# A change to a kernel

A Trainium2 kernel in raw Bass. Each change is traced through the code before it is run; then its result is given, and at the end why.

## The inputs

The reference program's inputs, by name, type and shape:

~~~text
x: float32 [8, 256, 144]
cond_1152: float32 [8, 144]
L0_cond_W_qkv: float32 [144, 432]
L0_cond_b_qkv: float32 [432]
L0_cond_W_proj: float32 [144, 144]
L0_cond_b_proj: float32 [144]
L0_cond_W_fc1: float32 [144, 576]
L0_cond_b_fc1: float32 [576]
L0_cond_W_fc2: float32 [576, 144]
L0_cond_b_fc2: float32 [144]
L0_cond_W_ada: float32 [144, 864]
L0_cond_b_ada: float32 [864]
L1_cond_P: float32 [144, 64]
L1_cond_W: float32 [2016, 144]
L1_cond_b: float32 [2016]
~~~

## The kernel

This version passes the check below. Parts that the changes do not touch are left out, as marked.

~~~python
from contextlib import ExitStack
import concourse.bass as bass
from concourse import mybir
F32 = mybir.dt.float32
BF16 = mybir.dt.bfloat16
ACT = mybir.ActivationFunctionType
ALU = mybir.AluOpType
AX = mybir.AxisListType
def cond_seq_program(nc, x, cond, w_qkv, b_qkv, w_proj, b_proj, w_fc1, b_fc1, w_fc2, b_fc2,
                     w_ada, b_ada, p_mat, w_rot, b_rot, out):
    B, L, C = x.shape
    H = 16
    D = C // H
# ... lines 14 to 16 left out
    LT = L // 128
# ... lines 18 to 23 left out
    SR = 6 * CB + 3
# ... lines 25 to 27 left out
    SQUARINGS = 14
    BP = B // 2
# ... lines 30 to 34 left out
    with ctx:
# ... lines 36 to 85 left out
        ef = sb("ef", [2 * R, BP, 2, 2 * R])
# ... lines 87 to 123 left out
        hrest = sb("hrest", [128, LT, 2, CB])
        hTa = sb("hTa", [128, 2, L])
        hTr = sb("hTr", [SR, 2, L], BF16)
# ... lines 127 to 129 left out
        qs = sb("qs", [128, 2, H, L], BF16)
        ks = sb("ks", [128, 2, H, L], BF16)
        ve = sb("ve", [128, 2, LT, H, 32])
        nm = sb("nm", [128, LT, H])
        nmb = sb("nmb", [128, LT, 2, H], BF16)
        nmT = sb("nmT", [2 * H, L], BF16)
        pex = sb("pex", [128, 4, 4, L])
        oT = sb("oT", [128, G, L])
        rden = sb("rden", [128, LT, H])
        otok = sb("otok", [128, LT, C + 1])
        oTa = sb("oTa", [128, L])
        oTb = sb("oTb", [CB + 1, L])
        res = sb("res", [128, LT, C])
# ... lines 143 to 146 left out
        x2c, osb = (late[:, at:at + 2 * LT * C].rearrange("p (s t c) -> p s t c", s=2, t=LT)
                    for at in (3 * L, 3 * L + 2 * LT * C))
        ps = [pb(f"ps{i}", [128, 512]) for i in range(2)]
        pst = [pb(f"pst{i}", [128, 4, L]) for i in range(2)]
        m6 = pb("m6", [128, 512])
        m7 = pb("m7", [128, 512])
        misc = {6: m6, 7: m7}
        S = {}
        def s(name):
# ... lines 156 to 166 stand in the diff
        class Shared:
            def __init__(self, stages, uses, first, base):
                self.where = {n: (bank, i, stages[st]) for bank, names in uses.items() for i, (n, st) in enumerate(names)}
                self.n = {bank: len(names) for bank, names in uses.items()}
# ... lines 171 to 174 left out
            def claim(self, pe, name, b):
                bank, k = self.at(name, b)
                if not (isinstance(k, int) and k == 0):
                    pe.wait_ge(s(f"bank{bank}_drained"), k)
                return misc[bank]
            def filled(self, ins, name):
                ins.then_inc(s(f"bank{self.where[name][0]}_filled"), 1)
            def skip(self, pe, name, b):
                self.claim(pe, name, b)
                pe.sem_inc(s(f"bank{self.where[name][0]}_filled"), 1)
                pe.sem_inc(s(f"bank{self.where[name][0]}_drained"), 1)
            def await_fill(self, eng, name, b):
                bank, k = self.at(name, b)
                eng.wait_ge(s(f"bank{bank}_filled"), k + 1)
                return misc[bank]
            def drained(self, ins, name):
                ins.then_inc(s(f"bank{self.where[name][0]}_drained"), 1)
            def await_drain(self, eng, name, b):
                bank, k = self.at(name, b)
                eng.wait_ge(s(f"bank{bank}_drained"), k + 1)
        def settled(eng, name):
            eng.sem_inc(s(f"{name}_passed"), 1)
        UA = Shared(A_STAGES, A_USES, A_FIRST, {6: 0, 7: 0})
        UB = Shared(B_STAGES, B_USES, B_FIRST, {bank: (A_LAST - A_FIRST + 1) * len(names) for bank, names in A_USES.items()})
        def real(b):
            return not isinstance(b, int) or 0 <= b < B
        def squares(t):
            return not isinstance(t, int) or 0 <= t < SQUARINGS // 2
        def later(b):
            return not isinstance(b, int) or b > 0
        def run(eng, first, last, lo, hi, turn):
            for t in range(first, lo):
                turn(t, t % 2)
            with eng.Fori(0, (hi - lo) // 2) as i:
                for u in range(2):
                    turn(i * 2 + (lo + u), (lo + u) % 2)
            for t in range(hi, last + 1):
                turn(t, t % 2)
# ... lines 213 to 218 stand in the diff
            return pst[e][0:R, :, :].rearrange("p (k a) l -> p k (a l)", k=2)[:, :, 0:2 * C]
        @block.sync
        def _(sp):
            sp.sem_inc(s("out_written"), 16)
# ... lines 223 to 264 left out
            def modulation(b, slot, at, n):
                if later(n):
                    sp.wait_ge(s("ms_loaded"), n * 16)
                    settled(sp, "sp")
                if not isinstance(n, int) or n >= 2:
                    sp.wait_ge(s("h_step"), n * 5 - 5)
                settled(sp, "sp")
# ... lines 272 to 279 stand in the diff
                    settled(sp, "sp")
                    sp.dma_start(qs[KS:KS + 2, (par + 1) % 2, :, :].rearrange("t h l -> t (h l)"), nmT[:, :]).then_inc(s("shift_loaded"), 16)
                if real(t + 2):
                    b = t + 2
                    UA.await_drain(sp, "qk2", b)
                    settled(sp, "sp")
                    if later(b):
# ... lines 287 to 295 left out
                    if real(t):
                        sp.wait_ge(s("exp_done"), t * 8 + 10)
                        settled(sp, "sp")
                    qkv = scr_qk.rearrange("t (k d h) n -> t k d (h n)", k=2, d=D)
                    for stack, which, runs in ((qs, 0, Q_RUNS), (ks, 1, K_RUNS)):
                        row = 0
                        for part, n, repeat in runs:
                            src = qkv[part:part + n, which]
                            if repeat > 1:
                                src = src.to_broadcast([repeat, D, H * L])
# ... lines 306 to 311 stand in the diff
                if real(t - 1):
                    sp.wait_ge(s("out_ready"), t)
                    settled(sp, "sp")
# ... lines 315 to 320 stand in the diff
        @block.gpsimd
        def _(pool):
            def zero_then_select(t, view, pattern, base, fill, name):
                nc.gpsimd.memset(t, 0.0).then_inc(s(name), 1)
# ... lines 325 to 339 left out
            nc.gpsimd.memset(otok[:, :, C:C + 1], 1.0).then_inc(s("h_one"), 1)
# ... lines 341 to 345 left out
            nc.gpsimd.memset(ve[:, :, :, :, :], 0.0).then_inc(s("ve_zeroed"), 1)
            pool.wait_ge(s("ve_zeroed"), 1)
            nc.gpsimd.memset(ve[:, :, :, :, D:D + 1], 1.0).then_inc(s("ve_zeroed"), 1)
# ... lines 349 to 352 left out
            with pool.Fori(0, R // 2) as i:
                for u in range(2):
                    done = i * 20 + 10 * u
                    def finished(ins):
                        ins.then_inc(s("sign_step"), 1)
# ... lines 358 to 379 left out
            def turn_b(t, par):
                if real(t):
                    UB.await_drain(pool, "fc2", t)
                    if not isinstance(t, int) or t >= 2:
                        pool.wait_ge(s("out_ready"), t - 1)
                    nc.gpsimd.tensor_tensor(x2c[:, par, :, :], xin[:, bass.ds(t * LT, LT), :], res[:, :, :], ALU.add).then_inc(s("x2_ready"), 1)
            run(pool, *B_TURNS, turn_b)
        @block.scalar
        def _(act):
            act.sem_inc(s("exp_done"), 2)
# ... lines 390 to 392 left out
            nc.scalar.copy(siluT_a[:, :], ps[0][:, 0:B]).then_inc(s("siluT_ready"), 1)
            nc.scalar.copy(siluT_b[:, :], ps[0][0:CB + 1, B:2 * B]).then_inc(s("siluT_ready"), 1)
            for i in range(4):
                act.wait_ge(s("wrTa_filled"), i + 1)
                nc.scalar.copy(wrT_a[:, :].rearrange("k (p r) -> k r p", r=VR)[:, 4 * i:4 * i + 4, :],
                               pst[i % 2][:, 0:2, :].rearrange("p a l -> p (a l)")[:, 0:4 * VP]
                               .rearrange("k (r p) -> k r p", p=VP)).then_inc(s("wrTa_ready"), 1)
            act.wait_ge(s("v_filled"), 1)
            for i in range(4):
                nc.scalar.copy(vsb[:, 504 * i:504 * i + 504], m6[32 * i:32 * i + B, 0:504]).then_inc(s("v_ready"), 1)
# ... lines 403 to 406 left out
            with act.Fori(0, R // 8) as i:
                for u in range(8):
                    act.wait_ge(s("elim_filled"), i * 16 + 2 * u + 2)
                    nc.scalar.copy(gm[:, R + 1:2 * R + 1], pst[1][0:R, 0, 0:R]).then_inc(s("inv_step"), 1)
            act.wait_ge(s("qn_ready"), 1)
            nc.scalar.activation(qn[:, 1:2], qn[:, 0:1], ACT.Sqrt).then_inc(s("qn_root"), 1)
# ... lines 413 to 419 stand in the diff
                u.drained(nc.scalar.copy(hTr[:, slot, :], m[0:SR, L:L + L // 2].bitcast(BF16)), "hT")
            def turn_a(t, par):
                def exps(g):
                    for mt in range(LT):
                        n = 2 * g + mt
                        act.wait_ge(s("scores_filled"), t * 8 + n + 1)
                        if mt == 0 and g >= 2:
                            UA.await_drain(act, f"oT{g - 2}", t)
                        nc.scalar.activation(pex[:, n % 4, :, :], pst[n % 2][:, :, :], ACT.Exp,
                                             scale=ATT_SCALE).then_inc(s("exp_done"), 1)
                def evac_oT(g):
                    m = UA.await_fill(act, f"oT{g}", t)
                    if g == 0 and later(t):
                        UA.await_drain(act, "tt1", t - 1)
                    UA.drained(nc.scalar.copy(oT[:, g, :], m[:, 0:L]), f"oT{g}")
                if real(t):
                    exps(0)
# ... lines 437 to 442 stand in the diff
                    evac_oT(3)
                if real(t + 2):
                    b = t + 2
                    m = UA.await_fill(act, "qk01", b)
                    if later(b):
# ... lines 448 to 451 left out
                    UA.drained(nc.scalar.copy(parts[:, 0, 0:2, :], both), "qk01")
                    m = UA.await_fill(act, "qk2", b)
                    nc.scalar.copy(qk32[:, 2, :], m[0:QC, 0:L])
                    UA.drained(nc.scalar.copy(parts[:, 0, 2, :], m[0:QC, 0:L]), "qk2")
                if real(t):
# ... lines 457 to 464 stand in the diff
            def turn_b(t, par):
                if real(t + 1):
                    b = t + 1
                    act.wait_ge(s("fc1_filled"), b + 1)
                    slot = (par + 1) % 2
                    if not isinstance(b, int) or b >= 2:
                        UB.await_drain(act, "fc2", b - 2)
                    nc.scalar.activation(gT[0:96, slot, 0:4, :], pst[slot][0:96, :, :], ACT.Gelu_apprx_tanh)
                    nc.scalar.activation(gT[0:96, slot, 4:6, :], ps[slot][0:96, :].rearrange("p (c l) -> p c l", c=2),
                                         ACT.Gelu_apprx_tanh).then_inc(s("gelu_done"), 1)
                if real(t - 1):
                    m = UB.await_fill(act, "x2T", t - 1)
                    nc.scalar.copy(x2Ta[:, :], m[:, 0:L])
                    UB.drained(nc.scalar.copy(x2Tb[:, :], m[0:CB, L:2 * L]), "x2T")
                    m = UB.await_fill(act, "z", t - 1)
                    UB.drained(nc.scalar.copy(zT[:, :], m[0:R, 0:L]), "z")
                if real(t + 2):
                    evac_hT(UB, t + 2, par)
            run(act, *B_TURNS, turn_b)
        @block.vector
        def _(dve):
            steps = [0]
            def then(ins, name="dve_step"):
                steps[0] += 1
                ins.then_inc(s("dve_step"), 1)
                dve.wait_ge(s("dve_step"), steps[0])
            dve.sem_inc(s("max_done"), 2)
            dve.wait_ge(s("wqkv_loaded"), 48)
            def by_channel(src, dst):
                for k in range(2):
                    nc.vector.tensor_copy(dst[:, C * k:C * k + C].rearrange("p (d h) -> p d h", h=H),
                                          src[:, C * k:C * k + C].rearrange("p (h d) -> p d h", d=D)).then_inc(s("wqk_ready"), 1)
# ... lines 497 to 500 left out
            nc.vector.tensor_tensor(silu[:, 0:C], csb[:, :], crec[:, :], ALU.mult).then_inc(s("silu_ready"), 1)
            for i in range(2):
                dve.wait_ge(s("ada_filled"), i + 1)
                nc.vector.tensor_copy(ada[:, 432 * i:432 * i + 432], ps[i][0:B, 0:432]).then_inc(s("ada_copied"), 1)
            dve.wait_ge(s("ada_copied"), 2)
            for i in (1, 4):
                nc.vector.tensor_scalar(ada[:, C * i:C * i + C], ada[:, C * i:C * i + C], 1.0, None, ALU.add).then_inc(s("ada_ready"), 1)
            for i in range(4):
                dve.wait_ge(s("wrTb_filled"), i + 1)
                nc.vector.tensor_copy(wrT_b[0:CB, :].rearrange("k (p r) -> k r p", r=VR)[:, 4 * i:4 * i + 4, :],
                                      ps[i % 2][0:CB, 0:4 * VP].rearrange("k (r p) -> k r p", p=VP)).then_inc(s("wrTb_ready"), 1)
            def statistics(n):
# ... lines 513 to 518 left out
                nc.vector.tensor_scalar(lnv[:, :], mv[:, :, 1], ATT_EPS, None, ALU.add).then_inc(s("lnv_ready"), 1)
# ... lines 520 to 538 left out
            nc.vector.tensor_copy(pT[:, :], pst[1][0:R, 0, 0:C]).then_inc(s("pT_ready"), 1)
            dve.wait_ge(s("ew_ready"), 3)
            then(nc.vector.reciprocal(rp[:, :], gm[0:1, 0:1]))
            nc.vector.tensor_scalar(ew[0:1, 0:R - 1], gm[0:1, 1:R], rp[0:1, 0:1], -1.0, ALU.mult, ALU.mult).then_inc(s("ew_set"), 1)
            state = pst[0][0:R, 0, 1:R + 1]
            def eliminated(i, u):
                dve.wait_ge(s("elim_filled"), i * 16 + 2 * u + 1)
                nc.vector.reciprocal(rp[:, :], state[0:1, 0:1]).then_inc(s("pivot"), 1)
# ... lines 547 to 549 left out
                nc.vector.tensor_scalar(ew[0:1, 0:R - 1], state[0:1, 1:R], rp[0:1, 0:1], -1.0, ALU.mult, ALU.mult).then_inc(s("ew_set"), 1)
# ... lines 551 to 556 left out
            nc.vector.tensor_copy(linvT[:, :], pst[1][0:R, 0, 0:R]).then_inc(s("linvT_ready"), 1)
# ... lines 558 to 560 left out
            nc.vector.tensor_reduce(qn[:, 0:1], qsq[:, :], AX.X, ALU.add).then_inc(s("qn_ready"), 1)
            dve.wait_ge(s("qn_root"), 1)
            then(nc.vector.reciprocal(qn[:, 2:3], qn[:, 1:2]))
            then(nc.vector.tensor_tensor(qn[:, 3:4], qn[:, 2:3], qn[:, 2:3], ALU.mult))
            then(nc.vector.tensor_tensor(qn[:, 4:5], qn[:, 3:4], qn[:, 0:1], ALU.mult))
            then(nc.vector.tensor_scalar(qn[:, 5:6], qn[:, 4:5], -0.5, 1.5, ALU.mult, ALU.add))
            then(nc.vector.tensor_tensor(qn[:, 6:7], qn[:, 5:6], qn[:, 2:3], ALU.mult))
            then(nc.vector.tensor_scalar(qt[0:R, :], qtu[:, :], qn[:, 6:7], None, ALU.mult))
            nc.vector.tensor_copy(qt[R:2 * R, :], qt[0:R, :]).then_inc(s("qt_ready"), 1)
            dve.wait_ge(s("q_filled"), 1)
            then(nc.vector.tensor_copy(qa[:, :], pst[1][:, 0, 0:R]))
            nc.vector.tensor_copy(qb[:, :], pst[1][0:CB, 0, R:2 * R]).then_inc(s("q_ready"), 1)
            nc.vector.tensor_scalar(q1[:, 0, 0:R], qa[0:R, :], 0.5, None, ALU.mult).then_inc(s("q_ready"), 1)
            def scaled_matrix():
# ... lines 575 to 580 left out
                then(nc.vector.tensor_tensor(q0[:, :, :], ub[:, :, :], blocks(pst[0]), ALU.subtract))
                for i in range(2):
                    nc.vector.tensor_scalar(aa[:, :, i, :], q0[:, :, :], (-1.0) ** i * 2.0 ** -SQUARINGS, None, ALU.mult).then_inc(s("aa_ready"), 1)
            def polynomial():
# ... lines 585 to 587 left out
                then(nc.vector.tensor_copy(a2[:, :, :], blocks(pst[1])))
                then(nc.vector.scalar_tensor_tensor(out=q0[:, :, :], in0=a2[:, :, :], scalar=1.0 / 24, in1=half_i[:, :, :], op0=ALU.mult, op1=ALU.add))
                for i in range(2):
                    nc.vector.scalar_tensor_tensor(out=qq[:, :, i, :], in0=aa[:, :, i, :], scalar=1.0 / 6, in1=q0[:, :, :],
                                                   op0=ALU.mult, op1=ALU.add).then_inc(s("qq_ready"), 1)
            def exponential_of_scaled():
                dve.wait_ge(s("e0_filled"), 1)
# ... lines 595 to 609 stand in the diff
                then(nc.vector.tensor_reduce(scol[:, :], sdia[:, :], AX.X, ALU.add))
                then(nc.vector.tensor_scalar(ss[0:R, :], srow[:, :], scol[:, 0:1], None, ALU.mult))
                then(nc.vector.tensor_copy(ss[R:2 * R, :], ss[0:R, :]))
                for e in range(2):
                    half = slice(R * e, R * e + R)
                    nc.vector.tensor_tensor(efs[half, :, :], ef[half, :, 1, half], ss[half, :].unsqueeze(1).to_broadcast([R, BP, R]),
                                            ALU.mult).then_inc(s("efs_ready"), 1)
# ... lines 617 to 621 left out
            def wide(v):
                return v.unsqueeze(1).to_broadcast([128, LT, C])
            def modulate(n, slot, u, b):
                dve.wait_ge(s("normed"), n + 1)
                dve.wait_ge(s("ms_loaded"), n * 16 + 16)
                nc.vector.tensor_tensor(hs[:, :, :], hb[:, :, :], wide(ms[:, slot, C:2 * C]), ALU.mult).then_inc(s("scaled"), 1)
                dve.wait_ge(s("scaled"), n + 1)
                if later(b):
                    u.await_drain(dve, "hT", b - 1)
                nc.vector.tensor_tensor(h[:, :, :], hs[:, :, :], wide(ms[:, slot, 0:C]), ALU.add).then_inc(s("h_step"), 1)
                rem = h[:, :, 128:C]
                def stacked(first, count):
                    return hr[:, :, CB * first:CB * (first + count)].rearrange("p t (i c) -> p t i c", c=CB)
                def repeated(v, count):
                    return v.unsqueeze(2).to_broadcast([128, LT, count, CB])
                dve.wait_ge(s("h_step"), n * 5 + 1)
                nc.vector.tensor_copy(stacked(0, 3), repeated(rem, 3)).then_inc(s("h_step"), 1)
                dve.wait_ge(s("h_step"), n * 5 + 2)
                nc.vector.tensor_tensor(hrest[:, :, 0, :], rem, hr[:, :, 0:CB], ALU.subtract).then_inc(s("h_step"), 1)
                dve.wait_ge(s("h_step"), n * 5 + 3)
                nc.vector.tensor_copy(stacked(3, 2), repeated(hrest[:, :, 0, :], 2)).then_inc(s("h_step"), 1)
                dve.wait_ge(s("h_step"), n * 5 + 4)
                nc.vector.tensor_tensor(hr[:, :, 5 * CB:6 * CB], hrest[:, :, 0, :], hr[:, :, 3 * CB:4 * CB], ALU.subtract).then_inc(s("h_step"), 1)
            def normalise(b, n):
                if later(n):
                    dve.wait_ge(s("scaled"), n)
                for t in range(LT):
                    i = b * LT + t
                    ins = nc.vector.tensor_scalar(hb[:, t, :], xin[:, bass.ds(i, 1), :].rearrange("p a c -> p (a c)"),
                                                  mv[:, bass.ds(i, 1), 0], rstd[:, bass.ds(i, 1)],
                                                  ALU.subtract, ALU.mult)
                ins.then_inc(s("normed"), 1)
            def gated(m, b, which):
                return nc.vector.tensor_tensor(res[:, :, :], m[:, 0:LT * C].rearrange("p (t c) -> p t c", t=LT),
                                               gates[:, which, bass.ds(b, 1), :].to_broadcast([128, LT, C]), ALU.mult)
            def turn_a(t, par):
                def maxima(us):
                    for u in us:
                        if real(t + 1):
                            k, lt = u // 2, u % 2
# ... lines 662 to 667 stand in the diff
                squared(0, 1, t)
                maxima(range(12, 16))
                if real(t + 1):
                    b = t + 1
                    dve.wait_ge(s("max_done"), b * 16 + 18)
# ... lines 673 to 682 stand in the diff
                    nc.vector.tensor_tensor(qkr[:, :, :], qk32[:, :, :], parts[:, 0, :, :], ALU.subtract).then_inc(s("rest_ready"), 1)
                    dve.wait_ge(s("rest_ready"), b + 1)
                    if later(b):
                        dve.wait_ge(s("parts_written"), b * 48)
# ... lines 687 to 709 stand in the diff
                    UA.drained(gated(m, t, 0), "proj")
# ... lines 711 to 720 stand in the diff
            dve.wait_ge(s("h_one"), 2)
            run(dve, *A_TURNS, turn_a)
            dve.wait_ge(s("x1_ready"), B + 1)
            statistics(2)
            nc.vector.memset(gT[96:97, :, :, :], 1.0).then_inc(s("gT_one"), 1)
            rotated_basis()
            def turn_b(t, par):
                if real(t + 2):
                    normalise(t + 2, t + 2 + B)
                    modulate(t + 2 + B, par, UB, t + 2)
                if real(t):
                    m = UB.await_fill(dve, "fc2", t)
                    if later(t):
                        dve.wait_ge(s("x2_ready"), t)
                    UB.drained(gated(m, t, 1), "fc2")
                if real(t - 1):
                    b = t - 1
                    m = UB.await_fill(dve, "w", b)
                    if not isinstance(t, int) or b >= 2:
                        dve.wait_ge(s("out_written"), b * 16)
                    dve.wait_ge(s("x2_ready"), b + 1)
                    slot = (par + 1) % 2
                    nc.vector.tensor_tensor(osb[:, slot, :, :], m[:, 0:LT * C].rearrange("p (t c) -> p t c", t=LT),
                                            x2c[:, slot, :, :], ALU.add).then_inc(s("out_ready"), 1)
# ... lines 745 to 748 left out
        def _(pe):
# ... lines 750 to 755 left out
            tr(ps[0][0:CB + 1, B:2 * B], silu[:, 128:C + 1], ident[0:B, 0:B]).then_inc(s("siluT_filled"), 1)
            pe.wait_ge(s("siluT_ready"), 2)
            pe.wait_ge(s("wada_loaded"), 48)
            for i in range(2):
                mm(ps[i][0:B, 0:432], siluT_a[:, :], wada_a[:, 432 * i:432 * i + 432], start=True, stop=False)
                mm(ps[i][0:B, 0:432], siluT_b[:, :], wada_b[:, 432 * i:432 * i + 432], start=False, stop=True).then_inc(s("ada_filled"), 1)
# ... lines 762 to 782 left out
            tr(pst[1][0:R, 0, 0:128], pa[:, :], ident[:, :])
            tr(pst[1][0:R, 0, 128:C], pbm[:, :], ident[0:CB, 0:CB])
            mm(pst[0][0:R, 0, 0:R], pa[:, :], pa[:, :], start=True, stop=False)
            mm(pst[0][0:R, 0, 0:R], pbm[:, :], pbm[:, :], start=False, stop=True).then_inc(s("gram_filled"), 1)
            pe.wait_ge(s("pT_ready"), 1)
            with pe.Fori(0, R // 8) as i:
                for u in range(8):
                    pe.wait_ge(s("ew_set"), i * 8 + u + 1)
                    settled(pe, "pe")
                    mm(pst[0][0:R, 0, 0:R + 1], ew[:, :], gm[:, 0:R + 1], start=True, stop=True).then_inc(s("elim_filled"), 1)
                    pe.wait_ge(s("inv_step"), i * 8 + u + 1)
                    settled(pe, "pe")
                    mm(pst[1][0:R, 0, 0:R], ew[:, :], gm[:, R + 1:2 * R + 1], start=True, stop=True).then_inc(s("elim_filled"), 1)
            pe.wait_ge(s("inv_step"), R + 1)
            tr(pst[1][0:R, 0, 0:R], gm[:, R + 1:2 * R + 1], ident[0:R, 0:R]).then_inc(s("linvT_filled"), 1)
            pe.wait_ge(s("linvT_ready"), 1)
            mm(pst[0][0:R, 0, 0:C], linvT[:, :], pT[:, :], start=True, stop=True).then_inc(s("qtu_filled"), 1)
            pe.wait_ge(s("qt_ready"), 1)
            tr(pst[1][:, 0, 0:R], qt[0:R, 0:128], ident[0:R, 0:R])
            tr(pst[1][0:CB, 0, R:2 * R], qt[0:R, 128:C], ident[0:R, 0:R]).then_inc(s("q_filled"), 1)
            def transpose_upper():
                pe.wait_ge(s("ub_ready"), 2)
                for p in range(BP):
                    last = tr(blocks(pst[0])[:, p, :], ub[:, p, :], ident[:, :])
                last.then_inc(s("upT_filled"), 1)
            def square_matrix():
                pe.wait_ge(s("aa_ready"), 2)
                for p in range(BP):
                    last = mm(blocks(pst[1])[:, p, :], aa[:, p, 1, :], aa[:, p, 0, :], start=True, stop=True)
# ... lines 812 to 817 stand in the diff
                        last = mm(o[:, p, e, :], a2[:, p, :], qq[:, p, e, :], start=True, stop=True)
                last.then_inc(s("e0_filled"), 1)
            def rotate_basis():
                pe.wait_ge(s("efs_ready"), 2)
# ... lines 822 to 827 left out
            def two_chunks(m, src):
                for lt in range(LT):
                    tr(m[:, 128 * lt:128 * lt + 128], src[:, lt, 0:128], ident[:, :])
                    k = src.shape[2] - 128
                    last = tr(m[0:k, L + 128 * lt:L + 128 * lt + 128], src[:, lt, 128:128 + k], ident[:, :])
                return last
            def project(o, a, b, wa, wb):
                mm(o, a, wa, start=True, stop=False)
                return mm(o, b, wb, start=False, stop=True)
            def transpose_h(u, b, n):
                pe.wait_ge(s("h_step"), n * 5 + 5)
                m = u.claim(pe, "hT", b)
                for lt in range(LT):
                    tr(m[:, 128 * lt:128 * lt + 128], h[:, lt, 0:128], ident[:, :])
                    last = tr(m[0:SR, L + 64 * lt:L + 64 * lt + 64].bitcast(BF16), hr[:, lt, :], identb[:, :])
                u.filled(last, "hT")
# ... lines 844 to 848 left out
            def turn_a(t, par):
                def use(name, b, make):
                    if real(b):
                        make(b)
                    else:
                        UA.skip(pe, name, b)
                def qk(name, chunks):
                    def make(b):
                        UA.await_drain(pe, "hT", b)
                        m = UA.claim(pe, name, b)
                        for c in chunks:
                            cols = slice(QC * c, QC * c + QC)
                            last = project(m[0:QC, (c % 2) * L:(c % 2) * L + L], wqk_a[:, cols], wqk_r[:, cols],
                                           hTa[:, par, :], hTr[:, par, :])
                        UA.filled(last, name)
                    use(name, t + 2, make)
                def by_token(lt):
                    def make(b):
                        UA.await_drain(pe, "oT3", b)
                        m = UA.claim(pe, f"tt{lt}", b)
                        for g in range(G):
                            last = tr(m[:, 128 * g:128 * g + 128], oT[:, g, 128 * lt:128 * lt + 128], ident[:, :])
                        UA.filled(last, f"tt{lt}")
                    use(f"tt{lt}", t, make)
                def max_scores(us):
                    if not real(t + 1):
                        return
                    slot = (par + 1) % 2
                    if us[0] == 0:
                        pe.wait_ge(s("stacks_loaded"), (t + 1) * 96 + 96)
# ... lines 879 to 896 stand in the diff
                    UA.filled(two_chunks(m, otok), "oc")
                def projection(b):
                    UA.await_drain(pe, "oc", b)
                    m = UA.claim(pe, "proj", b)
                    for lt in range(LT):
                        rows = slice(128 * lt, 128 * lt + 128)
                        last = project(m[:, C * lt:C * lt + C], oTa[:, rows], oTb[:, rows], wp_a[:, :], wp_b[:, :])
                    UA.filled(last, "proj")
                def scores(g):
                    if not real(t):
# ... lines 907 to 912 stand in the diff
                        n = 2 * g + mt
                        pe.wait_ge(s("exp_done"), t * 8 + n + 1)
                        for j in range(4):
                            last = mm(pst[n % 2][:, j, :], ks[0:KS + 2, par, 4 * g + j, 128 * mt:128 * mt + 128],
                                      qs[0:KS + 2, par, 4 * g + j, :], start=True, stop=True)
                        last.then_inc(s("scores_filled"), 1)
                def weighted(g):
                    def make(b):
                        m = UA.claim(pe, f"oT{g}", b)
                        for mt in range(LT):
                            pe.wait_ge(s("exp_done"), b * 8 + 2 * g + mt + 3)
                            for j in range(4):
                                last = mm(m[32 * j:32 * j + 32, 0:L], ve[:, par, mt, 4 * g + j, :], pex[:, (2 * g + mt) % 4, j, :],
                                          start=(mt == 0), stop=(mt == LT - 1))
                        UA.filled(last, f"oT{g}")
                    use(f"oT{g}", t, make)
                def shift(b):
                    pe.wait_ge(s("shift_ready"), b + 1)
                    m = UA.claim(pe, "nmT", b)
                    for lt in range(LT):
# ... lines 933 to 959 stand in the diff
                weighted(0)
                max_scores(range(2, 4))
# ... lines 962 to 967 stand in the diff
                max_scores(range(8, 10))
                weighted(2)
                max_scores(range(10, 12))
                square(0, 1)
                weighted(3)
                max_scores(range(12, 14))
# ... lines 974 to 988 stand in the diff
            pe.wait_ge(s("exp_done"), 8 * B + 2)
            rotate_basis()
            def turn_b(t, par):
                def use(name, b, make):
                    if real(b):
                        make(b)
                    else:
                        UB.skip(pe, name, b)
                def up_projection():
                    b, slot = t + 1, (par + 1) % 2
                    if not real(b):
                        return
                    UB.await_drain(pe, "hT", b)
                    if not isinstance(b, int) or b >= 2:
                        pe.wait_ge(s("gelu_done"), b - 1)
                    for c in range(FC):
                        o = pst[slot][0:96, c, :] if c < 4 else ps[slot][0:96, L * (c - 4):L * (c - 4) + L]
                        cols = slice(96 * c, 96 * c + 96)
                        last = project(o, wfc1_a[:, cols], wfc1_r[:, cols], hTa[:, slot, :], hTr[:, slot, :])
                    last.then_inc(s("fc1_filled"), 1)
                def x2_channels(b):
                    pe.wait_ge(s("x2_ready"), b + 1)
                    m = UB.claim(pe, "x2T", b)
                    UB.filled(two_chunks(m, x2c[:, (par + 1) % 2, :, :]), "x2T")
                def down_projection(b):
                    pe.wait_ge(s("gelu_done"), b + 1)
                    m = UB.claim(pe, "fc2", b)
                    for lt in range(LT):
                        for c in range(FC):
                            k = 97 if c == FC - 1 else 96
                            last = mm(m[:, C * lt:C * lt + C], gT[0:k, par, c, 128 * lt:128 * lt + 128], wfc2[0:k, c, :],
                                      start=(c == 0), stop=(c == FC - 1))
                    UB.filled(last, "fc2")
                def coordinates(b):
                    UB.await_drain(pe, "x2T", b)
                    m = UB.claim(pe, "z", b)
                    UB.filled(project(m[0:R, 0:L], qa[:, :], qb[:, :], x2Ta[:, :], x2Tb[:, :]), "z")
                def rotation(b):
                    UB.await_drain(pe, "z", b)
# ... lines 1028 to 1060 left out
~~~

## The check

Each version is built for the chip and then run in the instruction-level simulator with its race detector on. The run must end, and the outputs must be finite and agree with the reference within bounds. A version can fail by a data race, a semaphore race, a deadlock, NaN or inf, wrong values, a read of memory that it has not written, or a refusal by the build. The simulator fills memory that was never written with NaN and refuses most reads of bytes that still belong to an earlier tile.

## Change 1, to the kernel above

~~~diff
--- before.py
+++ after.py
@@ -156,11 +156,10 @@
             if name not in S:
                 S[name] = sem(name)
             return S[name]
-        A_STAGES = {"X": 0, "P": 0, "S": 0, "M": 1, "F": 2, "N": 3}
-        A_USES = {6: [("sq00", "S"), ("sq01", "S"), ("qk01", "F"), ("nmT", "M"), ("tt0", "P"), ("sq10", "S"), ("oc", "P"),
-                      ("hT", "N"), ("sq11", "S")],
-                  7: [("oT0", "X"), ("oT1", "X"), ("oT2", "X"), ("oT3", "X"), ("qk2", "F"), ("tt1", "P"), ("v", "F"), ("proj", "P")]}
-        A_FIRST, A_LAST = -3, B - 1
+        A_STAGES = {"X": 0, "P": 0, "S": 0, "M": 1, "F": 2, "N": 2}
+        A_USES = {6: [("sq00", "S"), ("hT", "N"), ("sq01", "S"), ("qk01", "F"), ("nmT", "M"), ("tt0", "P"), ("oc", "P")],
+                  7: [("oT0", "X"), ("oT1", "X"), ("oT2", "X"), ("oT3", "X"), ("qk2", "F"), ("tt1", "P"), ("proj", "P")]}
+        A_FIRST, A_LAST = -2, B - 1
         B_STAGES = {"R": -1, "D": 0, "U": 1, "N": 2}
         B_USES = {6: [("x2T", "R"), ("hT", "N"), ("w", "R")], 7: [("fc2", "D"), ("z", "R")]}
         B_FIRST, B_LAST = -2, B
@@ -213,6 +212,7 @@
         A_TURNS = (A_FIRST, A_LAST, 1, 5)
         B_TURNS = (B_FIRST, B_LAST, 1, 5)
         block = ctx.enter_context(nc.Block())
+        values_psum = pst[0][:, 0:2, :].rearrange("p a l -> p (a l)")[:, 0:LT * C]
         def blocks(bank):
             return bank[:, 0:2, :].rearrange("p a (b n) -> p (a b) n", n=2 * R)
         def rotated(e):
@@ -272,8 +272,6 @@
                 sp.dma_start(ms[:, slot, :], scr_ada[bass.ds(b, 1), at:at + 2 * C].rearrange("a n -> (a n)").partition_broadcast(128)
                              ).then_inc(s("ms_loaded"), 16)
             def turn_a(t, par):
-                if real(t + 3):
-                    modulation(t + 3, (par + 1) % 2, 0, t + 3)
                 if real(t + 1):
                     b = t + 1
                     UA.await_drain(sp, "nmT", b)
@@ -306,6 +304,8 @@
                             rows = D * n * repeat
                             sp.dma_start(stack[row:row + rows, par, :, :].rearrange("p h l -> p (h l)"), src).then_inc(s("stacks_loaded"), 16)
                             row += rows
+                if real(t + 3):
+                    modulation(t + 3, (par + 1) % 2, 0, t + 3)
             def turn_b(t, par):
                 if real(t + 2):
                     modulation(t + 2, par, 3 * C, t + 2 + B)
@@ -315,6 +315,7 @@
                     if not isinstance(t, int) or t >= 2:
                         sp.wait_ge(s("out_written"), t * 16)
                     sp.dma_start(out[bass.ds(t - 1, 1)].rearrange("a (t p) c -> p (a t) c", p=128), osb[:, (par + 1) % 2, :, :]).then_inc(s("out_written"), 16)
+            modulation(0, 0, 0, 0)
             run(sp, *A_TURNS, turn_a)
             run(sp, *B_TURNS, turn_b)
             sp.wait_ge(s("out_written"), 16 * B + 16)
@@ -413,7 +414,7 @@
             def evac_hT(u, b, slot):
                 m = u.await_fill(act, "hT", b)
                 if u is UA and (not isinstance(b, int) or b >= 2):
-                    UA.await_drain(act, "v", b - 2)
+                    act.wait_ge(s("values_filled"), b - 1)
                 if u is UB and (not isinstance(b, int) or b >= 2):
                     act.wait_ge(s("fc1_filled"), b - 1)
                 nc.scalar.copy(hTa[:, slot, :], m[:, 0:L])
@@ -437,6 +438,9 @@
                     exps(1)
                     evac_oT(0)
                     exps(2)
+                if real(t + 2):
+                    evac_hT(UA, t + 2, par)
+                if real(t):
                     evac_oT(1)
                     exps(3)
                     evac_oT(2)
@@ -457,8 +461,6 @@
                     m = UA.await_fill(act, "oc", t)
                     nc.scalar.copy(oTa[:, :], m[:, 0:L])
                     UA.drained(nc.scalar.copy(oTb[:, :], m[0:CB + 1, L:2 * L]), "oc")
-                if real(t + 3):
-                    evac_hT(UA, t + 3, (par + 1) % 2)
             run(act, *A_TURNS, turn_a)
             act.wait_ge(s("lnv_ready"), 2)
             nc.scalar.activation(lns[:, :], lnv[:, :], ACT.Sqrt).then_inc(s("lns_ready"), 1)
@@ -595,15 +597,23 @@
                 nc.vector.tensor_tensor(ef[:, :, :, :].rearrange("p b e n -> p (b e n)"), pst[0][:, :, :].rearrange("p a l -> p (a l)"),
                                         aa[:, :, :, :].rearrange("p b e n -> p (b e n)"), ALU.add).then_inc(s("ef_ready"), 1)
             def squared(level, i, t):
-                if squares(t):
-                    name = f"sq{level}{i}"
-                    m = UA.await_fill(dve, name, t)
-                    e = ef[:, 2 * i:2 * i + 2, :, :].rearrange("p b e n -> p (b e n)")
-                    UA.drained(nc.vector.scalar_tensor_tensor(out=e, in0=e, scalar=2.0, in1=m[:, :], op0=ALU.mult, op1=ALU.add), name)
+                if not squares(t):
+                    return
+                if level == 0:
+                    m = UA.await_fill(dve, f"sq0{i}", t)
+                else:
+                    m = ps[i]
+                    dve.wait_ge(s(f"sq1{i}_filled"), t + 1)
+                e = ef[:, 2 * i:2 * i + 2, :, :].rearrange("p b e n -> p (b e n)")
+                ins = nc.vector.scalar_tensor_tensor(out=e, in0=e, scalar=2.0, in1=m[:, :], op0=ALU.mult, op1=ALU.add)
+                if level == 0:
+                    UA.drained(ins, f"sq0{i}")
+                else:
+                    ins.then_inc(s(f"sq1{i}_drained"), 1)
             def rotated_basis():
                 dve.wait_ge(s("pivot_kept"), R)
                 for i in range(2):
-                    UA.await_drain(dve, f"sq1{i}", SQUARINGS // 2 - 1)
+                    dve.wait_ge(s(f"sq1{i}_drained"), SQUARINGS // 2)
                 then(nc.vector.tensor_scalar(sdia[:, :], pm[:, :], 0.0, 2.0, ALU.is_lt, ALU.mult))
                 then(nc.vector.tensor_scalar(srow[:, :], sdia[:, :], 1.0, None, ALU.subtract))
                 then(nc.vector.tensor_tensor(sdia[:, :], srow[:, :], ident[0:R, 0:R], ALU.mult))
@@ -662,6 +672,11 @@
                             dve.wait_ge(s("max_filled"), (t + 1) * 16 + u + 1)
                             nc.vector.tensor_reduce(nm[:, lt, 2 * k:2 * k + 2], ps[u % 2][:, :].rearrange("p (h l) -> p h l", h=2),
                                                     AX.X, ALU.max, negate=True).then_inc(s("max_done"), 1)
+                if isinstance(t, int) and t in (-2, -1):
+                    (scaled_matrix if t == -2 else polynomial)()
+                if real(t + 2):
+                    normalise(t + 2, t + 2)
+                    modulate(t + 2, par, UA, t + 2)
                 maxima(range(0, 6))
                 squared(0, 0, t)
                 maxima(range(6, 12))
@@ -673,10 +688,21 @@
                     nc.vector.tensor_copy(nmb[:, :, 0, :], nm[:, :, :]).then_inc(s("shift_high"), 1)
                     dve.wait_ge(s("shift_high"), b + 1)
                     nc.vector.tensor_tensor(nmb[:, :, 1, :], nm[:, :, :], nmb[:, :, 0, :], ALU.subtract).then_inc(s("shift_ready"), 1)
+                squared(1, 0, t)
+                if real(t + 1):
+                    b = t + 1
                     m = UA.await_fill(dve, "nmT", b)
                     if later(b):
                         dve.wait_ge(s("shift_loaded"), b * 16)
                     UA.drained(nc.vector.tensor_copy(nmT[:, :], m[0:2 * H, 0:L // 2].bitcast(BF16)), "nmT")
+                if real(t):
+                    for lt in range(LT):
+                        m = UA.await_fill(dve, f"tt{lt}", t)
+                        mh = m[:, :].rearrange("p (h e) -> p h e", e=32)
+                        nc.vector.reciprocal(rden[:, lt, :], mh[:, :, D]).then_inc(s("rden_ready"), 1)
+                        dve.wait_ge(s("rden_ready"), t * LT + lt + 1)
+                        UA.drained(nc.vector.tensor_tensor(otok[:, lt, 0:C].rearrange("p (h d) -> p h d", d=D), mh[:, :, 0:D],
+                                                           rden[:, lt, :].unsqueeze(2).to_broadcast([128, H, D]), ALU.mult), f"tt{lt}")
                 if real(t + 2):
                     b = t + 2
                     UA.await_drain(dve, "qk2", b)
@@ -687,23 +713,12 @@
                     nc.vector.tensor_copy(parts[:, 1, :, :], qkr[:, :, :]).then_inc(s("mid_ready"), 1)
                     dve.wait_ge(s("mid_ready"), b + 1)
                     nc.vector.tensor_tensor(parts[:, 2, :, :], qkr[:, :, :], parts[:, 1, :, :], ALU.subtract).then_inc(s("low_ready"), 1)
-                if real(t):
-                    for lt in range(LT):
-                        m = UA.await_fill(dve, f"tt{lt}", t)
-                        mh = m[:, :].rearrange("p (h e) -> p h e", e=32)
-                        nc.vector.reciprocal(rden[:, lt, :], mh[:, :, D]).then_inc(s("rden_ready"), 1)
-                        dve.wait_ge(s("rden_ready"), t * LT + lt + 1)
-                        UA.drained(nc.vector.tensor_tensor(otok[:, lt, 0:C].rearrange("p (h d) -> p h d", d=D), mh[:, :, 0:D],
-                                                           rden[:, lt, :].unsqueeze(2).to_broadcast([128, H, D]), ALU.mult), f"tt{lt}")
-                squared(1, 0, t)
+                squared(1, 1, t)
                 if real(t + 2):
-                    m = UA.await_fill(dve, "v", t + 2)
+                    dve.wait_ge(s("values_filled"), t + 3)
                     if real(t):
                         UA.await_drain(dve, "oT3", t)
-                    UA.drained(nc.vector.tensor_copy(ve[:, par, :, :, 0:D], m[:, 0:LT * C].rearrange("p (t h d) -> p t h d", t=LT, d=D)), "v")
-                if real(t + 3):
-                    normalise(t + 3, t + 3)
-                    modulate(t + 3, (par + 1) % 2, UA, t + 3)
+                    nc.vector.tensor_copy(ve[:, par, :, :, 0:D], values_psum.rearrange("p (t h d) -> p t h d", t=LT, d=D)).then_inc(s("values_used"), 1)
                 if real(t):
                     m = UA.await_fill(dve, "proj", t)
                     dve.wait_ge(s("x1_ready"), t + 1)
@@ -711,10 +726,8 @@
                     UA.await_drain(dve, "proj", t)
                     xb = xin[:, bass.ds(t * LT, LT), :]
                     nc.vector.tensor_tensor(xb, xb, res[:, :, :], ALU.add).then_inc(s("x1_ready"), 1)
-                squared(1, 1, t)
-                for turn, step in ((-3, scaled_matrix), (-2, polynomial), (-1, exponential_of_scaled)):
-                    if isinstance(t, int) and t == turn:
-                        step()
+                if isinstance(t, int) and t == -1:
+                    exponential_of_scaled()
             dve.sem_inc(s("x1_ready"), 1)
             dve.wait_ge(s("gates_loaded"), 32)
             dve.wait_ge(s("ve_zeroed"), 2)
@@ -812,6 +825,7 @@
                 last.then_inc(s("a2_filled"), 1)
             def times_square():
                 pe.wait_ge(s("qq_ready"), 2)
+                pe.wait_ge(s("values_used"), 2)
                 o = pst[0][:, :, :].rearrange("p a (e n) -> p a e n", e=2)
                 for p in range(BP):
                     for e in range(2):
@@ -879,18 +893,21 @@
                     for u in us:
                         k, lt = u // 2, u % 2
                         pe.wait_ge(s("max_done"), (t + 1) * 16 + u + 1)
+                        if u < 2 and later(t) and squares(t - 1):
+                            pe.wait_ge(s(f"sq1{u}_drained"), t)
                         for i in range(2):
                             hd = 2 * k + i
                             last = mm(ps[u % 2][:, L * i:L * i + L], qs[0:KS, slot, hd, 128 * lt:128 * lt + 128],
                                       ks[0:KS, slot, hd, :], start=True, stop=True)
                         last.then_inc(s("max_filled"), 1)
                 def values(b):
-                    m = UA.claim(pe, "v", b)
+                    if real(t):
+                        pe.wait_ge(s("exp_done"), t * 8 + 9)
                     for lt in range(LT):
                         rows = slice(128 * lt, 128 * lt + 128)
-                        last = project(m[:, C * lt:C * lt + C], hTa[:, par, rows], hTr[:, par, rows],
+                        last = project(values_psum[:, C * lt:C * lt + C], hTa[:, par, rows], hTr[:, par, rows],
                                        wqkv_a[:, 2 * C:3 * C], wqkv_r[:, 2 * C:3 * C])
-                    UA.filled(last, "v")
+                    last.then_inc(s("values_filled"), 1)
                 def channels(b):
                     UA.await_drain(pe, "tt1", b)
                     m = UA.claim(pe, "oc", b)
@@ -907,6 +924,8 @@
                         return
                     if g == 0:
                         pe.wait_ge(s("shift_loaded"), t * 16 + 16)
+                        if real(t + 1):
+                            pe.wait_ge(s("values_used"), t + 2)
                         if not later(t):
                             pe.wait_ge(s("ef_ready"), 1)
                     for mt in range(LT):
@@ -933,27 +952,32 @@
                         last = tr(m[0:2 * H, 64 * lt:64 * lt + 64].bitcast(BF16), nmb[:, lt, :, :].rearrange("p a h -> p (a h)"), identb[:, :])
                     UA.filled(last, "nmT")
                 def square(level, i):
-                    name = f"sq{level}{i}"
                     if not squares(t):
-                        UA.skip(pe, name, t)
+                        if level == 0:
+                            UA.skip(pe, f"sq0{i}", t)
                         return
                     if level == 1:
                         UA.await_drain(pe, f"sq0{i}", t)
-                    elif later(t):
-                        UA.await_drain(pe, f"sq1{i}", t - 1)
+                        pe.wait_ge(s("max_done"), (t + 1) * 16 + 17 + i)
+                        m = ps[i]
                     else:
-                        pe.wait_ge(s("ef_ready"), 1)
-                    m = UA.claim(pe, name, t)
+                        if later(t):
+                            pe.wait_ge(s(f"sq1{i}_drained"), t)
+                        else:
+                            pe.wait_ge(s("ef_ready"), 1)
+                        m = UA.claim(pe, f"sq0{i}", t)
                     o = m[:, :].rearrange("p (b e n) -> p b e n", b=2, e=2)
                     for b in range(2):
                         for e in range(2):
                             last = mm(o[:, b, e, :], ef[:, 2 * i + b, 1 - e, :], ef[:, 2 * i + b, e, :], start=True, stop=True)
-                    UA.filled(last, name)
+                    if level == 0:
+                        UA.filled(last, f"sq0{i}")
+                    else:
+                        last.then_inc(s(f"sq1{i}_filled"), 1)
                 def next_hT(b):
                     transpose_h(UA, b, b)
-                for turn, step in ((-3, transpose_upper), (-2, square_matrix), (-1, times_square)):
-                    if isinstance(t, int) and t == turn:
-                        step()
+                if isinstance(t, int) and t == -2:
+                    transpose_upper()
                 scores(0)
                 scores(1)
                 max_scores(range(0, 2))
@@ -962,6 +986,7 @@
                 scores(2)
                 max_scores(range(4, 6))
                 square(0, 0)
+                use("hT", t + 2, next_hT)
                 weighted(1)
                 max_scores(range(6, 8))
                 scores(3)
@@ -974,15 +999,17 @@
                 qk("qk01", (0, 1))
                 max_scores(range(14, 16))
                 qk("qk2", (2,))
+                square(1, 0)
                 use("nmT", t + 1, shift)
+                square(1, 1)
                 by_token(0)
                 by_token(1)
-                square(1, 0)
-                use("v", t + 2, values)
+                if real(t + 2):
+                    values(t + 2)
                 use("oc", t, channels)
                 use("proj", t, projection)
-                use("hT", t + 3, next_hT)
-                square(1, 1)
+                if isinstance(t, int) and t in (-2, -1):
+                    (square_matrix if t == -2 else times_square)()
             run(pe, *A_TURNS, turn_a)
             pe.wait_ge(s("mlp_loaded"), 80)
             pe.wait_ge(s("gT_one"), 1)
~~~

### Trace

1. Hunks in order.
 - A_USES/A_STAGES: bank 6 drops sq10, sq11 and moves hT to second place with stage 2; bank 7 drops "v"; A_FIRST goes from -3 to -2.
 - `values_psum`: first 288 fp32 per partition of pst[0].
 - sync: modulation(t+3) moves to the end of the turn, and modulation(0) is issued before the loop.
 - scalar: evac_hT waits on `values_filled` and runs for t+2 after exps(2).
 - vector `squared`: level 1 reads ps[i] under sq1{i}_filled/drained; rotated_basis waits on sq1{i}_drained.
 - vector turn: start-up steps and modulate(t+2) go first; the tt block precedes the qk parts; values are copied from pst[0] with `values_used`.
 - tensor: times_square waits on values_used; max_scores waits on sq1 drained; values, scores(0), square and the turn order change.

2. Sizes. `tensor_copy(ada[:, 432 * i:...])` twice gives 6C = 864, so C = 144; `ef[:, 2 * i:2 * i + 2` for i in 0,1 gives BP = 4, B = 8. m6 and ps are 512 fp32 wide, and `pst` [128, 4, L] with L = 256 is 4 KiB, two banks. values_psum is 288 fp32 in pst[0]'s first bank. Turns run -2..7, with 1..4 in the Fori.

3. Does the tensor issue order match the bank lists? Bank 6 per turn: square(0,0), hT, square(0,1), qk01, nmT, tt0, oc. Bank 7: oT0..oT3, qk2, tt1, proj. Both agree with A_USES. Stages agree too: hT, qk for t+2; nmT for t+1; the others for t. Every unreal use goes through `UA.skip`; level 1 of `square` returns with no skip, as it left the list. Each turn adds 7 to each bank, ten turns give 70, and UB's base is `(A_LAST - A_FIRST + 1) * len(names)` = 70. The body of `at` is left out, but it is unchanged and driven by these tables.

4. Start-up, turn -2. PE: transpose_upper; oT0, sq00 skipped; hT(0) waits `h_step` 5. DVE: scaled_matrix, normalise(0), modulate(0) waiting ms_loaded 16, which the pre-loop modulation(0) gives. ACT evacuates hT(0), then qk01 and qk2. PE skips nmT, tt0, tt1, runs values(0), skips oc and proj, then square_matrix. DVE makes the parts and copies the values at values_filled 1. SP finishes its turn and issues modulation(1). No cycle.

5. values(0) writes pst[0], which transpose_upper filled. Could scaled_matrix still be reading it? Its read is `then(nc.vector.tensor_tensor(q0..., blocks(pst[0]), ...))`, which makes DVE wait for completion; only then comes modulate(0), and PE passed h_step 5 before values(0). Ordered.

6. Turn -1: values(1) has no exp wait and no explicit values_used wait. Can it overwrite values(0) before the copy? PE's hT(1) waits h_step 10, whose increments are on DVE instructions after the turn -2 copy. The VectorE queue is strict FIFO by the Trainium skill's PSUM page, and the increment fires at completion. The passing code leans on the same completion order in `normalise`, where only the last of two instructions increments `normed`. The write is after the copy.

7. times_square at the end of turn -1 overwrites all of pst[0]. `pe.wait_ge(s("values_used"), 2)` covers values(0) and values(1); DVE makes that copy before exponential_of_scaled, which alone needs e0_filled. No cycle. scores(0) at t=0 waits ef_ready, so both the e0 read and the earlier a2 read of pst[1] are over.

8. Steady use of pst[0]. exp_done starts at 2. values(t+2) waits t*8+9, meaning n=6, the last even n, is finished; n=7 sits in pst[1]. Next turn's scores(0) waits values_used t+2: turn 0 needs 2 (b=0,1), turn 3 needs 5 (b up to 4), turn 6 needs 8. Turn 7 has real(8) false and no wait, but turn 6 already covered b=7 and no values are written at 6 or 7. The same waits order weighted's read of `ve[:, par]` after its write. The DVE overwrite of ve for t+2 waits oT3 of t.

9. Squarings in ps[i]. square(1,i) waits max_done (t+1)*16+17+i. With the initial 2, this means maxima u = 14+i have been read: at t=0 the values are 33 and 34; at t=6 they are 129 and 130, and the final count is 130. Reachable. The next max_scores for u = 0,1 waits sq1{u}_drained ≥ t: turn 1 needs 1, turn 6 needs 6. Turn 7 has no max_scores. rotated_basis waits 7 on each, matching seven turns 0..6, so later use of ps by the MLP is ordered through efs_ready.

10. Is ef ordered? square(0,i) waits sq1{i}_drained ≥ t, square(1,i) waits sq0{i} drained, and DVE's in-place update waits the matching fill. DVE's own read-after-write across levels passes through those PE waits. Operands are legal: e in SBUF, m the only PSUM input; the four matmuls fill 512 fp32, one bank, with start and stop each, so cleared bits harm no open group.

11. Deadlock in a middle turn t. DVE starts with modulate(t+2), needing SP's modulation at the end of SP turn t-1; that SP turn waits exp_done (t-1)*8+10, nmT and qk2 drains and the parts, all produced in turn t-1. modulate also waits hT(t+1) drained, done by ACT in turn t-1.
 PE then runs max up to u=5, square(0,0), hT. hT's claim needs sq00 drained; DVE drains it after maxima(0..6), already issued. ACT reaches evac_hT after exps(2), whose scores(2) precede hT on PE, and its values_filled t+1 comes from turn t-2. weighted(1) follows hT as evac_oT(1) follows evac_hT. square(0,1) comes after max 10-12, as DVE expects.

12. Tail of the turn. PE: square(1,0), nmT, square(1,1), tt0, tt1, values, oc, proj. DVE: shift, squared(1,0), nmT, tt0, tt1, parts, squared(1,1), values, proj. square(1,0) needs only maxima. nmT's claim needs qk01 drained by ACT, and tt1's needs qk2 drained by ACT; ACT waits there on fills already issued. The waits in ACT's left-out lines 448 to 451 cannot be checked; DVE's parts for the previous b were done a turn earlier. squared(1,1) after the tt block does not block PE before proj: PE's next wait on sq1 drained is in the next turn.

13. Buffers with moved timing. hTa/hTr slot par for t+2 last served qk and values of t; values_filled ≥ t+1 covers both by PE's in-order completion. ms: modulation(n) waits h_step n*5-5, which is modulate(n-2) complete; slots alternate as (par+1)%2 for t+3 and par for t+2. h and hr wait hT drained. In phase B, modulation(8) waits h_step 35 and ms_loaded 128, both reached.

14. Semaphores. Six new names, each with one incrementing engine and no clear; bank_drained has several incrementers, but each claim waits for all earlier uses, so they are totally ordered. No SBUF tensor grows.

15. Forecast. No fault appears in the printed lines. The riskiest new access is values(1) writing pst[0] in turn -1 with no direct values_used wait; `pe.wait_ge(s("h_step"), n * 5 + 5)` in transpose_h closes it through DVE's order. The remaining risk lies in left-out lines. The version should pass.

Verdict before the run: it passes the check (chance of passing: 84 in 100).

### Result

The version passed the check.

## Why change 1 passed

A near version failed with a data race:

~~~text
PsumBankConflict: PSUM bank conflict (core 0): DVE READ(pst0) and the earlier PE WRITE(pst0) both use PSUM bank 2, partitions 0-31, and nothing orders them: the earlier instruction is PE instruction #256 and engine DVE is only synchronized with PE instructions through #252.
Prior Instruction I-3005 :  PE Matmult out=[dt.float32@pst0_set+384:[[1024, 128], [1, 128]]] in=[dt.float32@qq_set+384:[[1024, 128], [1, 128]], dt.float32@a2_set+128:[[512, 128], [1, 128]]] start_tensor_calc=True stop_tensor_calc=True tile_size=(128, 128) tile_position=(0, 0) 
[cut]
~~~

From that version to this one:

~~~diff
--- before.py
+++ after.py
@@ -826,4 +826,5 @@
             def times_square():
                 pe.wait_ge(s("qq_ready"), 2)
+                pe.wait_ge(s("values_used"), 2)
                 o = pst[0][:, :, :].rearrange("p a (e n) -> p a e n", e=2)
                 for p in range(BP):
~~~

The tightest place is the first bank of pst[0] in turn -1. There `values_psum = pst[0][:, 0:2, :]...` holds values(1), and in the same PE turn `times_square` rewrites all of pst[0]. Its older wait, `qq_ready` 2, is met by `polynomial`, which DVE runs at the start of turn -1, before it copies values(1) out. So `qq_ready` orders nothing against that copy. `pe.wait_ge(s("values_used"), 2)` does: the second increment sits on DVE's copy of values(1).

The near version differs only by lacking that line. Its message sets PE instruction #256, a Matmult reading `a2_set` and `qq_set` and writing `pst0_set+384`, which is `times_square`, against a DVE READ(pst0) in bank 2. The printed part of the message does not name the DVE instruction. It is likely the copy into `ve`, since the other later read in turn -1, in `exponential_of_scaled`, first waits `e0_filled`.

The wait adds no cycle: DVE makes the copy before `exponential_of_scaled`. The deciding rule is the PSUM page's bank-collision rule, which the message also applies: two engines must be ordered by bank and quadrant.

On a chip. No chip run of this version is shown, and a pass in the simulator leaves that open.

The trace in hindsight. Step 7 decided it: it names `values_used` 2 as covering values(0) and values(1) before `times_square` overwrites pst[0], and shows no cycle. The near run confirms that this line is needed.

Step 12 is false in "square(1,0) needs only maxima": PE also waits `UA.await_drain(pe, f"sq0{i}", t)`. DVE drains sq00 before maxima 6 to 11, so the conclusion stands.

Step 1 is too broad in saying that the vector turn's start-up steps go first: `scaled_matrix` and `polynomial` do, while `exponential_of_scaled` stays at the end of turn -1, as step 7 uses it.

Step 15 ranked values(1) over values(0) as riskiest; the near failure lay one write later, at `times_square`. Steps 3 and 12 rested partly on left-out lines (the body of `at`, lines 448 to 451); the pass settles those doubts for the simulator. The counts 70, 129, 130, 35 and 128 recompute.

To carry over. When a result is moved into a PSUM tile that start-up steps also use, check for each later write that it is ordered after the last reader, for example by a wait that counts the last reader's own increment or that of a later compute instruction on the reader's engine, since an earlier semaphore from the same engine does not cover a copy issued after it.
